# A change to a kernel

A Trainium2 kernel in raw Bass. Each change is traced through the code before it is run; then its result is given, and at the end why.

## The inputs

From the reference program:

~~~python
kernel_name = 'mk_adj_ffn_d2_adj_r2_e361f4'
~~~

The reference program's inputs, by name, type and shape:

~~~text
x: float32 [4096, 128]
adj: int32 [4096, 4096]
L0_gnn_Wq: float32 [128, 128]
L0_gnn_Wk: float32 [128, 128]
L0_ffn_ln_w: float32 [128]
L0_ffn_ln_b: float32 [128]
L0_ffn_W: float32 [128, 128]
L0_ffn_b: float32 [128]
L1_gnn_Wq: float32 [128, 128]
L1_gnn_bq: float32 [128]
L1_gnn_Wk: float32 [128, 128]
L1_gnn_bk: float32 [128]
L1_gnn_Wv: float32 [128, 128]
L1_gnn_bv: float32 [128]
L1_ffn_W1: float32 [128, 512]
L1_ffn_b1: float32 [512]
L1_ffn_Wg: float32 [512, 8]
L1_ffn_bg: float32 [8]
L1_ffn_Wd: float32 [8, 512, 128]
L1_ffn_bd: float32 [8, 128]
~~~

## The kernel

This version passes the check below. Parts that the changes do not touch are left out, as marked.

~~~python
from contextlib import ExitStack
import concourse.bass as bass
from concourse import mybir
F32 = mybir.dt.float32
F16 = mybir.dt.float16
BF16 = mybir.dt.bfloat16
I32 = mybir.dt.int32
ALU = mybir.AluOpType
ACT = mybir.ActivationFunctionType
AX = mybir.AxisListType
ds = bass.ds
P = 128
N = 4096
D = 128
T = N // P
CHUNK = 512
CHUNKS = N // CHUNK
TPC = CHUNK // P
STEPS = T // 2
ADJ = 4
STEPS_KERNEL = 30
HID = 512
HC = HID // P
E = 8
LN_EPS = 1e-5
COS_EPS = 1e-4
X_PARTS = 4
UNIT = 64.0
SHIFT = 3.5
S_MAX = 7.25
REGION = N
ROW = 2 * D + 4
TAG, GATE = 2 * D, 2 * D + 1
# ... lines 34 to 40 stand in the diff
BLANKS = 8
EARLY = {"ident": D, "wkq_t": 2 * D}
LATE = {"center": D, "unaug": D + 1, "unaug_t": D, "w_ffn_t": D, "wq1": D, "wk1": D, "wv1_t": D, "w1": HID, "lnw": 1,
        "lnb": 1, "bq1": 1, "b1": HC, "wg": HC * E, "bg": TPC * E, "ranks": TPC * E}
ROWS = {"last_row": D, "b_ffn": D, "bv1": D}
class Core:
    def __init__(self, nc, ctx, io):
        self.nc, self.ctx, self.io = nc, ctx, io
    def sb(self, name, shape, dt=F32, ctx=None):
        return (ctx or self.ctx).enter_context(self.nc.sbuf_tensor(name, shape, dt))
    def ps(self, name, shape, ctx):
        return ctx.enter_context(self.nc.psum_tensor(name, shape, F32))
    def sem(self, name, ctx):
# ... lines 54 to 106 left out
def normalise_a(k, adj, adj_in):
    nc, io = k.nc, k.io
    with ExitStack() as ctx:
# ... lines 110 to 114 left out
        p_ft = k.ps("a_p_ft", [P, TPC * P], ctx)
        p_kq = [k.ps(f"a_p_kq{i}", [P, TPC, 2 * D], ctx) for i in range(2)]
        p_t = k.ps("a_p_t", [P, 2, TPC * P], ctx)
        names = ("f_ready", "rows_hi", "rows_lo", "ft_ready", "ft_copied", "kq_ready", "squared", "rooted", "clamped",
# ... lines 119 to 125 left out
        def _(sp):
            x = io["x"].rearrange("(t p) d -> p t d", p=P)
            for i in range(X_PARTS):
                part = slice(T // X_PARTS * i, T // X_PARTS * (i + 1))
# ... lines 130 to 132 left out
            for to, of in ((k.late[:], io["late"]), (k.rows[:], io["rows"]), (k.wd[:], io["wd"])):
# ... lines 134 to 137 left out
        def _(dve):
# ... lines 139 to 156 left out
            def normalise(g, b):
                if past(g, 2):
                    dve.wait_ge(s["ft_ready"], g - 1)
# ... lines 160 to 164 left out
                last.then_inc(s["f_ready"], 1)
# ... lines 166 to 180 left out
            def lows(g):
                dve.wait_ge(s["hi_ready"], g + 1)
                for w, lo, hi in ((0, k.mov_lo, k.mov_hi), (1, k.sta_lo, k.sta_hi)):
                    last = nc.vector.tensor_tensor(lo[:, ds(CHUNK * g, CHUNK)], p_t[:, w, :],
                                                   hi[:, ds(CHUNK * g, CHUNK)], ALU.subtract)
# ... lines 186 to 200 left out
        def _(pool):
# ... lines 202 to 205 left out
            nc.gpsimd.iota(k.kth[:], [[1, TILES]], base=0, channel_multiplier=0, allow_small_or_imprecise_dtypes=True)
# ... lines 207 to 217 left out
        def _(act):
# ... lines 219 to 233 left out
            def slot(i, b):
# ... lines 235 to 238 left out
                if has(i, 0):
                    act.wait_ge(s["ft_ready"], i + 1)
                    nc.scalar.copy(f_t[b][:], p_ft[:]).then_inc(s["ft_copied"], 1)
# ... lines 242 to 245 left out
        def _(pe):
            pe.wait_ge(early_in, 16)
            def keys_queries(g, b):
                pe.wait_ge(s["f_ready"], g + 1)
                if past(g, 1):
                    pe.wait_ge(s["ft_copied"], g)
                for t in range(TPC):
                    last = nc.tensor.transpose(p_ft[:, P * t:P * t + P], f[b][:, t, :], k.ident[:])
                last.then_inc(s["ft_ready"], 1)
# ... lines 255 to 261 left out
            def turn(g):
# ... lines 263 to 265 left out
                for t in range(TPC):
                    for w in range(2):
                        last = nc.tensor.transpose(p_t[:, w, P * t:P * t + P], unit[:, 2 * t + w, :], k.ident[:])
# ... lines 269 to 275 left out
def attention(k, tag, adj, adj_in, adj_rows=None):
    nc = k.nc
    is_a = tag == "a_"
    RING = 4
    LAG = 3
    POOL_STEP = 3
    QUADS = STEPS // 4
    LEAVE, TO_ROWS, FINISH = 3, 5, 6
    adj_dram = k.io["adj_t"]
    with ExitStack() as ctx:
        prob = [k.sb(f"{tag}prob{i}", [P, 2 * CHUNK], F32, ctx) for i in range(RING)]
        hi = [k.sb(f"{tag}hi{i}", [P, 2 * CHUNK], F16, ctx) for i in range(RING)]
        lo = [k.sb(f"{tag}lo{i}", [P, 2 * CHUNK], F16, ctx) for i in range(RING)]
        gathered = k.sb(tag + "gathered", [P, CHUNK], F32, ctx)
        small = k.sb(tag + "small", [P, 6, TPC], F32, ctx)
        rows = k.sb(tag + "rows", [P, 4, TPC, D], F32, ctx)
# ... lines 292 to 294 left out
        names = ("s_ready", "exp_ready", "masked", "hi_ready", "lo_ready", "lo_pool_ready", "o_ready", "gathered_ready",
                 "r_ready", "post", "row_part", "x_done", *(("split", "split_bd") if is_a else ("elu_exp",)))
        s = {n: k.sem(tag + n, ctx) for n in names}
        x_stats = row_stats(k, tag, ctx)
        if not is_a:
            experts = Experts(k, ctx, x_stats, s, adj_rows, prob, rows, p_s, p_o, p_r)
# ... lines 301 to 314 left out
        def _(sp):
# ... lines 316 to 323 left out
            if not is_a:
                experts.sync(sp)
        @block.tensor
        def _(pe):
            def scores(c, q, st):
                f = QUADS * c + q
                if exists(4 * f + st - 2):
                    pe.wait_ge(s["exp_ready"], 4 * f + st - 1)
# ... lines 332 to 339 left out
            def values(c, par, q, st):
                wait_split(pe, QUADS * c + q, st)
                for j in range(2):
                    begin = isinstance(q, int) and q == 0 and st == 0 and j == 0
                    end = isinstance(q, int) and q == QUADS - 1 and st == 3 and j == 1
                    part = slice(CHUNK * j, CHUNK * j + CHUNK)
                    v_hi, v_lo = (m[:, ds(2 * (4 * q + st) + j, 1), :] for m in (k.row_hi, k.row_lo))
                    nc.tensor.matmul(p_o[par][:], v_hi, hi[st][:, part], start=begin, stop=False, skip_group_check=True)
                    nc.tensor.matmul(p_o[par][:], v_hi, lo[st][:, part], start=False, stop=False, skip_group_check=True)
                    last = nc.tensor.matmul(p_o[par][:], v_lo, hi[st][:, part], start=False, stop=end,
                                            skip_group_check=True)
                last.then_inc(s["o_ready"], 1)
            def to_rows(c):
# ... lines 353 to 355 left out
                for t in range(TPC):
                    last = nc.tensor.matmul(p_r[:, t // 2, 129 * (t % 2):129 * (t % 2) + 129],
                                            gathered[:, P * t:P * t + P], (k.unaug if is_a else k.wv_aug)[:],
                                            start=True, stop=True)
                last.then_inc(s["r_ready"], 1)
            def steps(c, par, q):
                for st in range(4):
                    scores(c, q, st)
                    if st >= LAG:
                        if isinstance(q, int) and q == 0 and exists(c - 2):
                            pe.wait_ge(s["gathered_ready"], c - 1)
                        values(c, par, q, st - LAG)
                    elif not (isinstance(q, int) and q == 0):
                        values(c, par, q - 1, st - LAG + 4)
                    elif exists(c - 1):
                        values(c - 1, 1 - par, QUADS - 1, st - LAG + 4)
                    if isinstance(q, int) and 4 * q + st == TO_ROWS and exists(c - 1):
                        to_rows(c - 1)
            def chunk(c, par):
                steps(c, par, 0)
                steps(c, par, 1)
                with pe.Fori(2, QUADS) as q:
                    steps(c, par, q)
            chunk(0, 0)
            chunk(1, 1)
            with pe.Fori(1, CHUNKS // 2) as cc:
# ... lines 382 to 391 stand in the diff
                act.wait_ge(s["s_ready"], 4 * f + st + 1)
                if exists(f - 1):
                    wait_split(act, f - 1, st)
                nc.scalar.activation(prob[st][:], p_s[st % 2][:], ACT.Exp,
                                     bias=0.0 if is_a else k.shift[:, 0:1],
                                     scale=1.0 / UNIT ** 2 if is_a else k.g_unit[:, 0:1]).then_inc(s["exp_ready"], 1)
            def highs(f, st):
                act.wait_ge(s["masked"], 4 * f + st + 1)
                wait_used(act, f, st)
                nc.scalar.copy(hi[st][:], prob[st][:]).then_inc(s["hi_ready"], 1)
            def elu(c):
                act.wait_ge(s["row_part"], c + 1)
                nc.scalar.activation(rows[:, 2], rows[:, 1], ACT.Exp).then_inc(s["elu_exp"], 1)
            def chunk(c, first):
                for q in range(QUADS):
                    f = QUADS * c + q
                    for st in range(4):
# ... lines 409 to 411 left out
                        elif exists(f - 1):
                            highs(f - 1, 3)
                        if not is_a and not first and 4 * q + st == FINISH + 5:
                            elu(c - 1)
            peeled(act, CHUNKS, chunk)
            highs(QUADS * CHUNKS - 1, 3)
            if not is_a:
                experts.scalar(act, elu)
        @block.gpsimd
        def _(pool):
            def lows(f):
                pool.wait_ge(s["hi_ready"], 4 * f + POOL_STEP + 1)
                wait_used(pool, f, POOL_STEP)
                nc.gpsimd.tensor_tensor(lo[POOL_STEP][:], prob[POOL_STEP][:], hi[POOL_STEP][:],
                                        ALU.subtract).then_inc(s["lo_pool_ready"], 1)
            def split_weights(c, part):
# ... lines 428 to 430 left out
                wd, wd_hi, wd_lo = eighths(flat, HC * E * D)
                w1, w1_hi, w1_lo = eighths((k.w1, k.w1_hi, k.w1_lo), HID)
                if part == 0:
                    nc.gpsimd.tensor_tensor(wd, wd, k.e_scale[:, 1:2].broadcast_to([P, HC * E * D // CHUNKS]),
# ... lines 435 to 437 left out
                elif part == 1:
                    pool.wait_ge(s["split"], 4 * c + 2)
                    nc.gpsimd.tensor_copy(wd_hi, wd).then_inc(s["split"], 1)
                    nc.gpsimd.tensor_copy(w1_hi, w1).then_inc(s["split"], 1)
                elif part == 2:
                    pool.wait_ge(s["split"], 4 * c + 4)
                    nc.gpsimd.tensor_tensor(wd_lo, wd, wd_hi, ALU.subtract)
                    nc.gpsimd.tensor_tensor(w1_lo, w1, w1_hi, ALU.subtract)
            def split_biases(part):
# ... lines 447 to 450 left out
                elif part < 3:
# ... lines 452 to 456 left out
            def chunk(c, first):
                for q in range(QUADS):
                    lows(QUADS * c + q)
                    if is_a:
                        split_weights(c, q)
                    if is_a and first:
# ... lines 463 to 466 left out
            if is_a:
                invert_rows(k, x_stats, pool, CHUNKS - 1)
            else:
                experts.gpsimd(pool, 2 * STEPS * CHUNKS)
        @block.vector
        def _(dve):
            def mask(c, q, st):
                f = QUADS * c + q
                dve.wait_ge(s["exp_ready"], 4 * f + st + 1)
# ... lines 476 to 479 left out
            def lows(f, st):
# ... lines 481 to 484 left out
                nc.vector.tensor_tensor(lo[st][:], prob[st][:], hi[st][:], ALU.subtract).then_inc(s["lo_ready"], 1)
            def leave(c, par):
                dve.wait_ge(s["o_ready"], STEPS * (c + 1))
                if exists(c - 1):
                    dve.wait_ge(s["r_ready"], c)
                nc.vector.tensor_copy(gathered[:], p_o[par][:]).then_inc(s["gathered_ready"], 1)
            def tile(c, t):
                return k.x[:, ds(TPC * c + t, 1), :]
            def finish_a(c, part):
# ... lines 494 to 499 left out
                elif part == 1:
# ... lines 501 to 503 left out
                elif part == 2:
                    dve.wait_ge(s["row_part"], 7 * c + 4)
                    nc.vector.tensor_tensor(w_rstd, w, k.rstd[:, ds(TPC * c, TPC)], ALU.mult).then_inc(s["row_part"], 1)
                elif part == 3:
# ... lines 508 to 513 left out
                elif part == 4:
                    dve.wait_ge(s["row_part"], 7 * c + 7)
                    for t in range(TPC):
                        last = nc.vector.tensor_scalar(rows[:, 0, t, :], tile(c, t), x_factor[:, t:t + 1],
                                                       offset[:, t:t + 1], ALU.mult, ALU.add)
                    last.then_inc(s["x_done"], 1)
                elif part == 5:
                    dve.wait_ge(s["x_done"], c + 1)
                    for t in range(TPC):
                        last = nc.vector.scalar_tensor_tensor(tile(c, t), r_row[t], inv_den[:, t:t + 1],
                                                              rows[:, 0, t, :], ALU.mult, ALU.add)
                    last.then_inc(s["post"], 1)
                elif part == 6:
                    dve.wait_ge(s["post"], c + 1)
                    measure_rows(k, x_stats, c)
            def finish_b(c, part):
                some_den, inv_den = small[:, 0, :], small[:, 1, :]
                att, negative, expo, total = (rows[:, i] for i in range(4))
# ... lines 532 to 535 left out
                elif part == 1:
                    dve.wait_ge(s["x_done"], 5 * c + 1)
                    nc.vector.reciprocal(inv_den, some_den).then_inc(s["x_done"], 1)
                elif part == 2:
# ... lines 540 to 543 left out
                elif part == 3:
# ... lines 545 to 549 left out
                elif part == 4:
                    dve.wait_ge(s["x_done"], 5 * c + 3)
                    nc.vector.tensor_scalar(negative, att, 0.0, None, ALU.min).then_inc(s["row_part"], 1)
                elif part == 7:
                    dve.wait_ge(s["elu_exp"], c + 1)
                    nc.vector.scalar_tensor_tensor(total, att, 0.0, expo, ALU.max, ALU.add).then_inc(s["x_done"], 1)
                elif part == 8:
                    dve.wait_ge(s["x_done"], 5 * c + 4)
                    nc.vector.scalar_tensor_tensor(x, total, -1.0, x, ALU.add, ALU.add).then_inc(s["x_done"], 1)
                elif part == 9:
                    dve.wait_ge(s["x_done"], 5 * c + 5)
                    measure_rows(k, x_stats, c)
            finish = finish_a if is_a else finish_b
            def chunk(c, par):
                for q in range(QUADS):
                    for st in range(4):
                        mask(c, q, st)
                        if st > 0:
                            lows(QUADS * c + q, st - 1)
                        elif exists(QUADS * c + q - 1):
                            lows(QUADS * c + q - 1, 3)
                        if exists(c - 1):
                            if 4 * q + st == LEAVE:
                                leave(c - 1, 1 - par)
                            if 4 * q + st >= FINISH:
                                finish(c - 1, 4 * q + st - FINISH)
            chunk(0, 0)
            chunk(1, 1)
            with dve.Fori(1, CHUNKS // 2) as cc:
# ... lines 579 to 590 stand in the diff
        scaled = k.sb("w_scaled", [P, D], F32, ctx)
        row = k.sb("w_row", [1, 4, D], F32, ctx)
        m_qk = k.sb("w_m_qk", [P, D], F32, ctx)
        square = k.sb("w_square", [P, HID], F32, ctx)
        bound = k.sb("w_bound", [P, 2, HC], F32, ctx)
        own, every = (k.sb("w_" + n, [P, 4], F32, ctx) for n in ("own", "every"))
        p_w, p_bias, p_qk, p_bq, p_m, p_v, p_b = (k.ps("w_p_" + n, [P, D], ctx)
                                                  for n in ("w", "bias", "qk", "bq", "m", "v", "b"))
        names = ("scaled", "bias", "qk", "first", "second", "squared", "columns", "rooted", "bounds", "owned",
                 "all_ready", "e_scale")
        s = {n: k.sem("w_" + n, ctx) for n in names}
        wd = k.wd[:].rearrange("p c e d -> p (c e d)")
        wg = k.wg[:]
# ... lines 604 to 606 left out
        def _(dve):
# ... lines 608 to 610 left out
            nc.vector.tensor_reduce(own[:, 2:3], wg, AX.X, ALU.max, apply_absolute_value=True).then_inc(s["owned"], 1)
# ... lines 612 to 660 left out
        def _(act):
# ... lines 662 to 664 left out
            nc.scalar.activation(bound[:, 0, :], p_b[:, 0:HC], ACT.Sqrt, scale=float(D)).then_inc(s["rooted"], 1)
# ... lines 666 to 670 left out
        def _(pe):
# ... lines 672 to 678 left out
            for c in range(HC):
# ... lines 680 to 686 left out
def recurrence(k, x_stats):
# ... lines 688 to 694 left out
    with ExitStack() as ctx:
# ... lines 696 to 703 left out
        names = ("start_ready", "y_ready", "tanh_ready", "h_ready", "z_ready", "measured", "padded", "rstd_ready",
# ... lines 705 to 710 left out
        def _(sp):
            sp.dma_start(k.bd_parts[0:3, :], k.bd_three[:].rearrange("o i d -> o (i d)")).then_inc(k.blanked, 16)
            rows = k.sorted.rearrange("(n p) w -> p n w", p=P)
            each = E * REGION // P // BLANKS
            for i in range(BLANKS):
                last = each * (i + 1) + (1 if i == BLANKS - 1 else 0)
                sp.dma_start(rows[:, each * i:last, :], k.blank[:].unsqueeze(1).broadcast_to([P, last - each * i, ROW]))\
                    .then_inc(k.blanked, 16)
        @block.tensor
        def _(pe):
            def start(m):
                pe.wait_ge(s["start_ready"], m + 1)
                if m >= YB:
                    pe.wait_ge(s["h_ready"], m - YB + 1)
                nc.tensor.matmul(p_y[m % YB][:], k.ident[:], z_unit[m][:], start=True, stop=True).then_inc(s["y_ready"], 1)
            def turn(i, g, first):
# ... lines 727 to 733 left out
                for t in range(TPC):
                    last = nc.tensor.transpose(p_t[g % TB][:, P * t:P * t + P], z_unit[g][:, D * t:D * t + D], k.ident[:])
                last.then_inc(s["t_ready"], 1)
            def linear(n, g):
                pe.wait_ge(s["zt_ready"], n + 1)
                pe.wait_ge(s["h_ready"], n + G - YB + 1)
# ... lines 740 to 756 left out
        def _(act):
# ... lines 758 to 760 left out
            def silus(n, g):
                act.wait_ge(s["h_ready"], n + 1)
# ... lines 763 to 771 left out
            def leave(n, g):
                act.wait_ge(s["t_ready"], n + 1)
                nc.scalar.copy(z_t[g % R][:], p_t[g % TB][:]).then_inc(s["zt_ready"], 1)
            stages = ((0, tanhs), (1, silus), (UNIT_LAG, unit), (LEAVE_LAG, leave))
# ... lines 776 to 786 left out
        def _(dve):
# ... lines 788 to 791 left out
            def add_tanh(n, g):
                dve.wait_ge(s["tanh_ready"], n + 1)
                nc.vector.scalar_tensor_tensor(h[g % R][:], tanh[g % R][:], 0.01, p_y[g % YB][:], ALU.mult, ALU.add)\
                    .then_inc(s["h_ready"], 1)
# ... lines 796 to 820 left out
            for g in range(G):
                dve.wait_ge(s["y_ready"], ITEMS + g + 1)
                xr = k.x[:, TPC * g:TPC * g + TPC, :]
                nc.vector.tensor_tensor(xr, xr, tiles(p_y[g % YB]), ALU.add).then_inc(s["h_ready"], 1)
                dve.wait_ge(s["h_ready"], ITEMS + g + 1)
                measure_rows(k, x_stats, g)
        @block.gpsimd
        def _(pool):
# ... lines 829 to 835 left out
            def unit(n, g):
                pool.wait_ge(s["rstd_ready"], n + 1)
                own = slice(DVE_TILES[g], DVE_TILES[g] + POOL_TILES[g])
# ... lines 839 to 846 left out
def normalise_b(k, x_stats, adj, adj_in):
    nc = k.nc
    with ExitStack() as ctx:
# ... lines 850 to 855 left out
        p_ft = k.ps("n_p_ft", [P, TPC * P], ctx)
# ... lines 857 to 859 left out
        names = ("preset", "f_ready", "rows_hi", "rows_lo", "ft_ready", "ft_copied", "hi_ready", "lo_ready", "g_ready",
# ... lines 861 to 867 left out
        def _(dve):
            for i in range(2):
                nc.vector.memset(f[i][:, :, D - 1:D], 1.0).then_inc(s["preset"], 1)
            def slot(i, b):
                if has(i, 0):
                    if past(i, 2):
                        dve.wait_ge(s["ft_ready"], i - 1)
# ... lines 875 to 879 left out
                    last.then_inc(s["f_ready"], 1)
# ... lines 881 to 908 left out
        def _(act):
            def slot(i, b):
                if has(i, 0):
                    act.wait_ge(s["ft_ready"], i + 1)
# ... lines 913 to 915 left out
                    nc.scalar.copy(f_t[b][:], p_ft[:]).then_inc(s["ft_copied"], 1)
                    nc.scalar.copy(k.sta_hi[:, ds(CHUNK * i, CHUNK)], p_ft[:]).then_inc(s["hi_ready"], 1)
# ... lines 918 to 926 left out
        def _(pe):
            pe.wait_ge(s["preset"], 2)
            def slot(i, b):
                if has(i, 0):
                    pe.wait_ge(s["f_ready"], i + 1)
                    if past(i, 1):
                        pe.wait_ge(s["hi_ready"], i)
                    for t in range(TPC):
                        last = nc.tensor.transpose(p_ft[:, P * t:P * t + P], f[b][:, t, :], k.ident[:])
                    last.then_inc(s["ft_ready"], 1)
# ... lines 937 to 957 left out
def scale_queries(k):
    nc = k.nc
    with ExitStack() as ctx:
# ... lines 961 to 1005 left out
        def _(pe):
            def four(i, first):
                for b in range(4):
# ... lines 1009 to 1012 left out
                    for t in range(TPC):
                        last = nc.tensor.transpose(p_t[b][:, P * t:P * t + P], unit[b][:, t, :], k.ident[:])
                    last.then_inc(s["t_ready"], 1)
            peeled(pe, CHUNKS // 4, four)
def row_maxima(k):
    nc = k.nc
    LIFT = 384.0
    with ExitStack() as ctx:
# ... lines 1021 to 1034 left out
        TRANSFERS = CHUNKS * STEPS // 2
        def wide(eng):
            return eng.value_load(k.wide_scores[0:1, 0:1], min_val=0, max_val=1) > 0
        @block.sync
        def _(sp):
            with sp.If(wide(sp)):
# ... lines 1041 to 1044 left out
        def _(pe):
            with pe.If(wide(pe)):
                with pe.Fori(0, CHUNKS) as c:
                    q_hi, q_lo = (m[:, ds(CHUNK * c, CHUNK)] for m in (k.mov_hi, k.mov_lo))
                    with pe.Fori(0, STEPS) as st:
                        pe.wait_ge(s["s_free"], STEPS * c + st + 1)
# ... lines 1051 to 1057 left out
                    pe.wait_ge(s["run_step"], (2 * STEPS + 1) * (c + 1))
                    for t in range(TPC):
                        last = nc.tensor.transpose(p_t[:, P * t:P * t + P], run[:, P * t:P * t + P], k.ident[:])
                    last.then_inc(s["turned"], 1)
                    pe.wait_ge(s["unit_ready"], c + 1)
                    for t in range(TPC):
                        last = nc.tensor.transpose(p_q[:, P * t:P * t + P], unit[:, t, :], k.ident[:])
                    last.then_inc(s["q_turned"], 1)
        @block.scalar
        def _(act):
            with act.If(wide(act)):
                act.wait_ge(s["lift_set"], 1)
                nc.scalar.activation(lifted[:, 0:1], lift[:], ACT.Identity).then_inc(s["s_free"], 1)
                with act.Fori(0, CHUNKS) as c:
                    with act.Fori(0, STEPS) as st:
                        act.wait_ge(s["s_ready"], STEPS * c + st + 1)
                        act.wait_ge(s["s_free"], STEPS * c + st + 1)
                        act.wait_ge(s["adj_free"], STEPS * c + st + 1)
# ... lines 1076 to 1079 left out
        def _(dve):
            with dve.If(wide(dve)):
# ... lines 1082 to 1084 left out
                with dve.Fori(0, CHUNKS) as c:
                    nc.vector.memset(run[:], 0.0).then_inc(s["run_step"], 1)
                    with dve.Fori(0, STEPS // 2) as q:
                        for half in range(2):
                            n = STEPS * c + 2 * q + half
# ... lines 1090 to 1116 left out
class Experts:
    RING = 4
    def __init__(self, k, ctx, x_stats, attended, adj_rows, prob, rows, p_s, p_o, p_r):
        self.k, self.x_stats, self.attended = k, x_stats, attended
# ... lines 1121 to 1123 left out
        self.pack = [flat[:, width * c:width * c + width].rearrange("p (t w) -> p t w", w=ROW) for c in range(room)]
        self.pack += [k.sb(f"x_pack{c}", [P, TPC, ROW], F32, ctx) for c in range(room, CHUNKS)]
        self.f_hi = [k.mov_hi[:, CHUNK * i:CHUNK * i + CHUNK] for i in range(2)]
        self.f_lo = [k.mov_lo[:, CHUNK * i:CHUNK * i + CHUNK] for i in range(2)]
        self.hid = [[prob[2 * i + h // 2][:, CHUNK * (h % 2):CHUNK * (h % 2) + CHUNK] for h in range(HC)] for i in range(2)]
        self.hid_hi, self.hid_lo = ([[m[:, CHUNK * (HC * i + h):CHUNK * (HC * i + h + 1)] for h in range(HC)] for i in range(2)]
# ... lines 1130 to 1138 left out
        self.first = k.sb("x_first", [P, SETS, E], F32, ctx)
        self.taken = k.sb("x_taken", [P, SETS, E], F32, ctx)
        self.tall = k.sb("x_tall", [P, E, T // SETS], F32, ctx)
        self.count = k.sb("x_count", [P, 3, E], F32, ctx)
        self.prefix = k.sb("x_prefix", [P, E, E], F32, ctx)
        self.past_e = k.sb("x_past_e", [P, TILES, E], F32, ctx)
        self.past_n = k.sb("x_past_n", [P, TILES, E], F32, ctx)
        self.line = k.sb("x_line", [P, 5, TILES], F32, ctx)
        self.order, self.routed = (k.sb("x_" + n, [P, SETS * TILES], I32, ctx) for n in ("order", "routed"))
        self.got = [k.sb(f"x_got{i}", [P, TPC, ROW], F32, ctx) for i in range(self.RING)]
        self.done = [rows[:, i] for i in range(2)]
        self.to_row = [k.sb(f"x_to_row{i}", [P, TPC], I32, ctx) for i in range(2)]
        self.p_h = [p_s[h // 2][:, CHUNK * (h % 2):CHUNK * (h % 2) + CHUNK] for h in range(HC)]
        self.p_ft = [p[:] for p in p_o]
        self.p_y = [p_r[:, i, :].rearrange("p (t d) -> p t d", t=TPC) for i in range(2)]
        self.p_l = p_r[:, 0, 0:TPC * E].rearrange("p (t e) -> p t e", e=E)
        self.p_rank = p_r[:, 1, 0:(TPC + 1) * E].rearrange("p (t e) -> p t e", e=E)
        names = ("f_ready", "ft_ready", "ft_hi", "ft_lo", "h_ready", "gelu_ready", "l_ready", "logits", "shifts", "exps",
                 "choices", "choosing", "placing", "weighing", "x_copied", "rank_ready", "weighed", "taken", "table",
                 "hi_ready", "lo_ready", "y_ready", "done")
        self.s = {n: k.sem("x_" + n, ctx) for n in names}
        self.sent = [k.sem(f"x_sent{i}", ctx) for i in range(SETS)]
        self.got_in = [k.sem(f"x_got_in{i}", ctx) for i in range(self.RING)]
        self.stored = [k.sem(f"x_stored{i}", ctx) for i in range(2)]
    def stored_by(self, q):
        return 16 * sum(SPANS[q % 2:q + 1:2])
# ... lines 1165 to 1172 stand in the diff
                sp.wait_ge(s["done"], STARTS[q - ring + 1])
                sp.wait_ge(s["ft_ready"], CHUNKS + q - ring + 1)
            for t in range(SPANS[q]):
                j = STARTS[q] + t
                row = sp.value_load(self.routed[0:1, j:j + 1], min_val=0, max_val=E * REGION)
# ... lines 1178 to 1184 stand in the diff
                pe.wait_ge(s["f_ready"], n + 1)
                rows, count = self.pack[n], TPC
            else:
                q = n - CHUNKS
                pe.wait_ge(self.got_in[q % self.RING], self.got_by(q))
                rows, count = self.got[q % self.RING], SPANS[q]
            if n > 1:
                pe.wait_ge(s["ft_lo"], n - 1)
# ... lines 1193 to 1219 stand in the diff
            hot = self.one_hot[c % 2]
            for t in range(TPC + 1):
                if t < TPC:
                    nc.tensor.matmul(self.p_rank[:, t, :], k.before_row[:], hot[:, t, :], start=True, stop=(t == 0))
                for u in range(t):
                    last = nc.tensor.matmul(self.p_rank[:, t, :], k.ones_bf[:], hot[:, u, :], start=(t == TPC and u == 0),
                                            stop=(u == t - 1))
            last.then_inc(s["rank_ready"], 1)
        def products(q):
            own = [ds(pe.value_load(self.order[0:1, j:j + 1], min_val=0, max_val=(E - 1) * D), D)
                   for j in range(STARTS[q], STARTS[q + 1])]
            pe.wait_ge(s["lo_ready"], HC * (q + 1))
            if q > 1:
                pe.wait_ge(s["done"], STARTS[q - 1])
            if q == 0:
                pe.wait_ge(s["logits"], CHUNKS)
            if q == 1:
                pe.wait_ge(s["taken"], CHUNKS + 1)
            for t in range(SPANS[q]):
                out, tile = self.p_y[q % 2][:, t, :], slice(P * t, P * t + P)
                nc.tensor.matmul(out, k.ones_bf[0:3, :], k.bd_parts[0:3, own[t]], start=True, stop=False)
                for h in range(HC):
                    hi, lo = self.hid_hi[q % 2][h][:, tile], self.hid_lo[q % 2][h][:, tile]
                    w_hi, w_lo = (w[:, h, :, :].rearrange("p e d -> p (e d)")[:, own[t]] for w in (k.wd_hi, k.wd_lo))
                    nc.tensor.matmul(out, hi, w_hi, start=False, stop=False)
# ... lines 1245 to 1272 stand in the diff
            products(q)
    def scalar(self, act, elu):
        k, s, nc = self.k, self.s, self.k.nc
        def front(n):
            act.wait_ge(s["ft_ready"], n + 1)
            if n > 1:
                act.wait_ge(s["h_ready"], HC * (n - 1))
            wide = slice(0, P * (TPC if n < CHUNKS else SPANS[n - CHUNKS]))
            nc.scalar.copy(self.f_hi[n % 2][:, wide], self.p_ft[n % 2][:, wide]).then_inc(s["ft_hi"], 1)
        def gelu(n, h):
            act.wait_ge(s["h_ready"], HC * n + h + 1)
            if 1 < n < CHUNKS + 2:
                act.wait_ge(s["l_ready"], n - 1)
            elif n > 1:
                act.wait_ge(s["lo_ready"], HC * (n - 2 - CHUNKS) + h + 1)
            wide = slice(0, P * (TPC if n < CHUNKS else SPANS[n - CHUNKS]))
            nc.scalar.activation(self.hid[n % 2][h][:, wide], self.p_h[h][:, wide], ACT.Gelu, bias=k.b1[:, h:h + 1],
                                 scale=k.e_unit[:, 3:4]).then_inc(s["gelu_ready"], 1)
        def highs(q, h):
            n = CHUNKS + q
            act.wait_ge(s["gelu_ready"], HC * n + h + 1)
            if q > 1 and h == 0:
                act.wait_ge(s["y_ready"], q - 1)
            wide = slice(0, P * SPANS[q])
            nc.scalar.activation(self.hid_hi[q % 2][h][:, wide], self.hid[n % 2][h][:, wide], ACT.Copy,
                                 scale=k.e_scale[:, 0:1]).then_inc(s["hi_ready"], 1)
        def exps(c):
            act.wait_ge(s["shifts"], c + 1)
            if c > 0:
# ... lines 1302 to 1324 stand in the diff
            gelu(n, 3)
            highs(q, 2)
# ... lines 1327 to 1333 stand in the diff
        def wide(a):
            return a.unsqueeze(2).broadcast_to([P, TPC, E])
        def rows(c):
            dve.wait_ge(self.x_stats["inverting"], 3 * c + 3)
            for t in range(TPC):
                last = normalised(k, self.pack[c][:, t, 0:D], c, t)
            last.then_inc(s["f_ready"], 1)
        def rows_low(n):
            dve.wait_ge(s["ft_hi"], n + 1)
            if n > 1:
                dve.wait_ge(s["h_ready"], HC * (n - 1))
            some = slice(0, P * (TPC if n < CHUNKS else SPANS[n - CHUNKS]))
            nc.vector.tensor_tensor(self.f_lo[n % 2][:, some], self.p_ft[n % 2][:, some], self.f_hi[n % 2][:, some],
                                    ALU.subtract).then_inc(s["ft_lo"], 1)
        def choose(c):
            dve.wait_ge(s["l_ready"], c + 1)
            nc.vector.tensor_tensor(logit[:].rearrange("p t e -> p (t e)"), self.p_l.rearrange("p t e -> p (t e)"),
                                    k.bg, ALU.add).then_inc(s["logits"], 1)
            dve.wait_ge(s["logits"], c + 1)
# ... lines 1353 to 1356 left out
            nc.vector.tensor_tensor(self.shifted[c % 2][:], logit[:], wide(red[:, 0, :]), ALU.subtract).then_inc(s["shifts"], 1)
            nc.vector.tensor_tensor(chosen[:, 0], logit[:], wide(red[:, 0, :]), ALU.is_equal).then_inc(s["choosing"], 1)
            dve.wait_ge(s["choosing"], 4 * c + 2)
            nc.vector.tensor_tensor(chosen[:, 1], chosen[:, 0], k.ranks[:], ALU.mult).then_inc(s["choosing"], 1)
# ... lines 1361 to 1365 left out
            nc.vector.tensor_tensor(self.one_hot[c % 2][:], chosen[:, 1], wide(red[:, 1, :]), ALU.is_equal)\
# ... lines 1367 to 1380 left out
        def weigh(c):
# ... lines 1382 to 1386 left out
            nc.vector.tensor_copy(self.pack[c][:, :, TAG], k.tags[:, TPC * c:TPC * c + TPC])
            nc.vector.tensor_scalar(self.pack[c][:, :, GATE], red[:, 3, :], k.e_back[:, 0:1], None, ALU.mult)\
                .then_inc(s["weighed"], 1)
        def table(part):
            own = slice(TILES * part, TILES * part + TILES)
# ... lines 1392 to 1399 left out
            nc.vector.tensor_tensor(tall[:], count[:, 0, :].unsqueeze(2).broadcast_to([P, E, T // SETS]),
                                    line[:, 0, 0:T // SETS].unsqueeze(1).broadcast_to([P, E, T // SETS]), ALU.is_gt)\
# ... lines 1402 to 1410 left out
            nc.vector.tensor_tensor(past_e[:], count[:, 2, :].unsqueeze(1).broadcast_to([P, TILES, E]),
                                    k.kth[:].unsqueeze(2).broadcast_to([P, TILES, E]), ALU.is_le).then_inc(s["placing"], 1)
            dve.wait_ge(s["placing"], done + 7)
            nc.vector.tensor_reduce(line[:, 1, :], past_e[:], AX.X, ALU.add).then_inc(s["placing"], 1)
            nc.vector.tensor_tensor(past_n[:], past_e[:], count[:, 1, :].unsqueeze(1).broadcast_to([P, TILES, E]), ALU.mult)\
# ... lines 1416 to 1425 left out
            nc.vector.tensor_scalar(self.routed[:, own], line[:, 4, :], float(REGION // SETS * part), float(E * REGION),
                                    ALU.add, ALU.min).then_inc(s["table"], 1)
        def lows(q, h):
            n = CHUNKS + q
            dve.wait_ge(s["hi_ready"], HC * q + h + 1)
            some = slice(0, P * SPANS[q])
            nc.vector.scalar_tensor_tensor(self.hid_lo[q % 2][h][:, some], self.hid[n % 2][h][:, some], k.e_scale[:, 0:1],
                                           self.hid_hi[q % 2][h][:, some], ALU.mult, ALU.subtract).then_inc(s["lo_ready"], 1)
        def send_back(q):
            par, got = q % 2, self.got[q % self.RING]
            if q > 1:
                dve.wait_ge(self.stored[par], self.stored_by(q - 2))
            nc.vector.tensor_copy(self.to_row[par][:, 0:SPANS[q]], got[:, 0:SPANS[q], TAG])
            dve.wait_ge(s["y_ready"], q + 1)
# ... lines 1440 to 1455 stand in the diff
        for c in range(CHUNKS):
            nc.vector.memset(self.pack[c][:, :, GATE + 1:ROW], 0.0)
        for c in range(CHUNKS):
            if c + 2 < CHUNKS:
# ... lines 1460 to 1474 stand in the diff
            if 0 < q < GROUPS - 1:
                rows_low(CHUNKS + q + 1)
            lows(q, HC - 1)
            if q == 0:
                places(CHUNKS - 1)
                weigh(CHUNKS - 1)
                table(SETS - 1)
            if q > 0:
                send_back(q - 1)
        send_back(GROUPS - 1)
    TABLE = 12
    def placed(self, c):
        return 3 * c + self.TABLE * (c // HALF)
    def gpsimd(self, pool, masks):
        k, s, nc = self.k, self.s, self.k.nc
        def copy_x(c):
            nc.gpsimd.tensor_copy(self.pack[c][:, :, D:2 * D], k.x[:, TPC * c:TPC * c + TPC, :]).then_inc(s["x_copied"], 1)
        def send(c):
            pool.wait_ge(s["x_copied"], c + 1)
            pool.wait_ge(s["f_ready"], c + 1)
            pool.wait_ge(s["weighed"], c + 1)
            for t in range(TPC):
                nc.gpsimd.indirect_dma_start(k.sorted, bass.IndirectOffsetOnAxis(self.to_place[c][:, t:t + 1], 0),
                                             self.pack[c][:, t, :], None).then_inc(self.sent[c // HALF], 16)
        def store(q):
            par = q % 2
            for t in range(SPANS[q]):
                pool.wait_ge(s["done"], STARTS[q] + t + 1)
                nc.gpsimd.indirect_dma_start(k.io["out"], bass.IndirectOffsetOnAxis(self.to_row[par][:, t:t + 1], 0),
                                             self.done[par][:, t, :], None, bounds_check=N - 1, oob_is_err=False)\
                    .then_inc(self.stored[par], 16)
        pool.wait_ge(k.blanked, 16 * (BLANKS + 1))
        pool.wait_ge(self.attended["masked"], masks // 2)
        copy_x(0)
        copy_x(1)
        invert_rows(k, self.x_stats, pool, CHUNKS - 1)
        for c in range(CHUNKS):
            if c + 2 < CHUNKS:
                copy_x(c + 2)
            send(c)
        for q in range(GROUPS):
            store(q)
        for par in range(2):
            pool.wait_ge(self.stored[par], self.stored_by(GROUPS - 2 + par))
def build(nc, io):
    with ExitStack() as ctx:
        k = Core(nc, ctx, io)
        k.x = k.sb("x_rows", [P, T, D])
        k.row_hi, k.row_lo = (k.sb(n, [P, T, D], F16) for n in ("row_hi", "row_lo"))
        k.mov_hi, k.mov_lo = (k.sb(n, [P, N], F16) for n in ("mov_hi", "mov_lo"))
        k.sta_hi, k.sta_lo = (k.sb(n, [P, N], F16) for n in ("sta_hi", "sta_lo"))
        k.x_stats = k.sb("x_stats", [P, T // 2, 6])
        k.rstd, k.empty = (k.sb(n, [P, T]) for n in ("rstd", "empty"))
        k.early = k.sb("early", [P, sum(EARLY.values())])
        k.late = k.sb("late", [P, sum(LATE.values())])
        k.rows = k.sb("rows", [1, sum(ROWS.values())])
        packed = {}
        for tensor, widths in ((k.early, EARLY), (k.late, LATE), (k.rows, ROWS)):
            packed.update(columns(tensor, widths))
        k.ident, k.wkq_t, k.center, k.unaug, k.unaug_t = (packed[n] for n in ("ident", "wkq_t", "center", "unaug", "unaug_t"))
        k.w_ffn_t, k.wq1, k.wk1, k.wv1_t, k.w1 = (packed[n] for n in ("w_ffn_t", "wq1", "wk1", "wv1_t", "w1"))
        k.lnw, k.lnb, k.bq1, k.b1, k.wg, k.bg = (packed[n] for n in ("lnw", "lnb", "bq1", "b1", "wg", "bg"))
        k.last_row, k.b_ffn, k.bv1 = (packed[n] for n in ("last_row", "b_ffn", "bv1"))
        k.ranks = packed["ranks"].rearrange("p (t e) -> p t e", e=E)
# ... lines 1539 to 1552 left out
        k.w1_hi, k.w1_lo = (k.sb(n, [P, HID], F16) for n in ("w1_hi", "w1_lo"))
        k.wd_hi, k.wd_lo = (k.sb(n, [P, HC, E, D], F16) for n in ("wd_hi", "wd_lo"))
# ... lines 1555 to 1559 left out
        k.kth = k.sb("kth", [P, TILES])
        k.upto = k.sb("upto", [P, E, E])
        k.region = k.sb("region", [P, E])
        k.sorted = nc.dram_tensor("sorted_rows", (E * REGION + P, ROW), F32, kind="Internal").ap()
# ... lines 1564 to 1566 left out
        with ExitStack() as span:
            k.wd = k.sb("wd_raw", [P, HC, E, D], ctx=span)
# ... lines 1569 to 1583 left out
def kernel(**inputs):
# ... lines 1585 to 1592 left out
    parts = {
        "ident": eye, "wkq_t": np.concatenate([a["L0_gnn_Wk"].T, a["L0_gnn_Wq"].T], axis=1),
# ... lines 1595 to 1597 left out
        "bq1": a["L1_gnn_bq"].reshape(D, 1), "b1": a["L1_ffn_b1"].reshape(HC, P).T,
        "wg": a["L1_ffn_Wg"].reshape(HC, P, E).transpose(1, 0, 2).reshape(P, HC * E),
        "bg": np.broadcast_to(a["L1_ffn_bg"], (P, TPC, E)).reshape(P, TPC * E),
        "ranks": np.broadcast_to(np.arange(E, 0, -1, dtype=np.float32), (P, TPC, E)).reshape(P, TPC * E),
        "last_row": eye[D - 1:], "b_ffn": a["L0_ffn_b"].reshape(1, D), "bv1": a["L1_gnn_bv"].reshape(1, D),
    }
    early, late, rows = (np.concatenate([parts[n] for n in names], axis=1) for names in (EARLY, LATE, ROWS))
    arrays = {
        "x": a["x"], "early": early, "late": late, "rows": rows,
        "adj_t": a["adj"].reshape(CHUNKS, CHUNK, STEPS // 2, 2, 2, P).transpose(0, 2, 5, 3, 4, 1)
                         .reshape(CHUNKS * STEPS // 2, P, 2, 2 * CHUNK),
        "wd": a["L1_ffn_Wd"].reshape(E, HC, P, D).transpose(2, 1, 0, 3),
# ... lines 1610 to 1619 left out
~~~

## The check

Each version is built for the chip and then run in the instruction-level simulator with its race detector on. The run must end, and the outputs must be finite and agree with the reference within bounds. A version can fail by a data race, a semaphore race, a deadlock, NaN or inf, wrong values, a read of memory that it has not written, or a refusal by the build. The simulator fills memory that was never written with NaN and refuses most reads of bytes that still belong to an earlier tile.

## Change 1, to the kernel above

~~~diff
--- before.py
+++ after.py
@@ -34,7 +34,8 @@
 SETS = 2
 HALF = CHUNKS // SETS
 TILES = T // SETS + E - 1
-SPANS = [min(TPC, TILES - t) for t in range(0, TILES, TPC)] * SETS
+SPANS = [4, 4, 4, 4, 4, 3] + [4, 4, 4, 4, 4, 2, 1]
+FIRST_B = 6
 STARTS = [sum(SPANS[:q]) for q in range(len(SPANS) + 1)]
 GROUPS = len(SPANS)
 NOWHERE = 2.0 * N
@@ -382,10 +383,12 @@
                 chunk(2 * cc, 0)
                 chunk(2 * cc + 1, 1)
             for st in range(4 - LAG, 4):
+                if not is_a and st == 3:
+                    experts.first_rows(pe, STEPS * CHUNKS)
                 values(CHUNKS - 1, 1, QUADS - 1, st)
             to_rows(CHUNKS - 1)
             if not is_a:
-                experts.tensor(pe, STEPS * CHUNKS)
+                experts.tensor(pe)
         @block.scalar
         def _(act):
             def exps(f, st):
@@ -579,12 +582,12 @@
                 chunk(2 * cc, 0)
                 chunk(2 * cc + 1, 1)
             lows(QUADS * CHUNKS - 1, 3)
-            leave(CHUNKS - 1, 1)
             if is_a:
+                leave(CHUNKS - 1, 1)
                 for part in range(STEPS - FINISH):
                     finish(CHUNKS - 1, part)
             else:
-                experts.vector(dve, finish)
+                experts.vector(dve, leave, finish)
 def prepare_weights(k):
     nc = k.nc
     with ExitStack() as ctx:
@@ -1165,8 +1168,8 @@
     def sync(self, sp):
         k, s, ring = self.k, self.s, self.RING
         for q in range(GROUPS):
-            part = q // (GROUPS // SETS)
-            if q % (GROUPS // SETS) == 0:
+            part = 0 if q < FIRST_B else 1
+            if q in (0, FIRST_B):
                 sp.wait_ge(s["table"], part + 1)
                 sp.wait_ge(self.sent[part], 16 * T // SETS)
             if q >= ring:
@@ -1178,7 +1181,14 @@
                 sp.dma_start(self.got[q % ring][:, t, :], k.sorted[ds(row, P), :]).then_inc(self.got_in[q % ring], 16)
     def got_by(self, q):
         return 16 * sum(SPANS[q % self.RING:q + 1:self.RING])
-    def tensor(self, pe, steps):
+    def first_rows(self, pe, steps):
+        k, s, nc = self.k, self.s, self.k.nc
+        pe.wait_ge(s["f_ready"], 1)
+        for t in range(TPC):
+            last = nc.tensor.transpose(self.p_ft[0][:, P * t:P * t + P], self.pack[0][:, t, 0:D], k.ident[:])
+        last.then_inc(s["ft_ready"], 1)
+        pe.wait_ge(self.attended["exp_ready"], steps)
+    def tensor(self, pe):
         k, s, nc = self.k, self.s, self.k.nc
         def turn_rows(n):
             if n < CHUNKS:
@@ -1193,27 +1203,30 @@
             for t in range(count):
                 last = nc.tensor.transpose(self.p_ft[n % 2][:, P * t:P * t + P], rows[:, t, 0:D], k.ident[:])
             last.then_inc(s["ft_ready"], 1)
+        def layer(n, h):
+            if h == 0:
+                pe.wait_ge(s["ft_lo"], n + 1)
+            wide = slice(0, P * (TPC if n < CHUNKS else SPANS[n - CHUNKS]))
+            hi, lo, out = self.f_hi[n % 2][:, wide], self.f_lo[n % 2][:, wide], self.p_h[h][:, wide]
+            if n > 0:
+                pe.wait_ge(s["gelu_ready"], HC * (n - 1) + h + 1)
+            w_hi, w_lo = (w[:, P * h:P * h + P] for w in (k.w1_hi, k.w1_lo))
+            nc.tensor.matmul(out, w_hi, hi, start=True, stop=False)
+            nc.tensor.matmul(out, w_hi, lo, start=False, stop=False)
+            nc.tensor.matmul(out, w_lo, hi, start=False, stop=True).then_inc(s["h_ready"], 1)
         def hidden(n):
-            pe.wait_ge(s["ft_lo"], n + 1)
-            wide = slice(0, P * (TPC if n < CHUNKS else SPANS[n - CHUNKS]))
-            hi, lo = self.f_hi[n % 2][:, wide], self.f_lo[n % 2][:, wide]
             for h in range(HC):
-                if n > 0:
-                    pe.wait_ge(s["gelu_ready"], HC * (n - 1) + h + 1)
-                w_hi, w_lo = (w[:, P * h:P * h + P] for w in (k.w1_hi, k.w1_lo))
-                out = self.p_h[h][:, wide]
-                nc.tensor.matmul(out, w_hi, hi, start=True, stop=False)
-                nc.tensor.matmul(out, w_hi, lo, start=False, stop=False)
-                nc.tensor.matmul(out, w_lo, hi, start=False, stop=True).then_inc(s["h_ready"], 1)
-        def logits(c):
-            pe.wait_ge(s["gelu_ready"], HC * (c + 1))
-            if c > 0:
-                pe.wait_ge(s["logits"], c)
-            for t in range(TPC):
-                for h in range(HC):
-                    last = nc.tensor.matmul(self.p_l[:, t, :], self.hid[c % 2][h][:, P * t:P * t + P], k.wg[:, E * h:E * h + E],
-                                            start=(h == 0), stop=(h == HC - 1))
-            last.then_inc(s["l_ready"], 1)
+                layer(n, h)
+        def logits(c, t):
+            if t == 0:
+                pe.wait_ge(s["gelu_ready"], HC * (c + 1))
+                if c > 0:
+                    pe.wait_ge(s["logits"], c)
+            for h in range(HC):
+                last = nc.tensor.matmul(self.p_l[:, t, :], self.hid[c % 2][h][:, P * t:P * t + P], k.wg[:, E * h:E * h + E],
+                                        start=(h == 0), stop=(h == HC - 1))
+            if t == TPC - 1:
+                last.then_inc(s["l_ready"], 1)
         def ranks(c):
             pe.wait_ge(s["choices"], c + 1)
             pe.wait_ge(s["taken"], c + 1)
@@ -1245,28 +1258,27 @@
                     nc.tensor.matmul(out, hi, w_lo, start=False, stop=False)
                     last = nc.tensor.matmul(out, lo, w_hi, start=False, stop=(h == HC - 1))
             last.then_inc(s["y_ready"], 1)
-        turn_rows(0)
         turn_rows(1)
-        pe.wait_ge(self.attended["exp_ready"], steps)
         hidden(0)
         pe.wait_ge(self.attended["post"], CHUNKS)
-        for c in range(CHUNKS - 1):
-            turn_rows(c + 2)
-            hidden(c + 1)
-            if c > 0:
-                ranks(c - 1)
-            logits(c)
-        ranks(CHUNKS - 2)
-        logits(CHUNKS - 1)
-        turn_rows(CHUNKS + 1)
-        hidden(CHUNKS)
+        for c in range(CHUNKS):
+            if c + 2 < CHUNKS:
+                turn_rows(c + 2)
+            elif c == CHUNKS - 1:
+                turn_rows(CHUNKS)
+                turn_rows(CHUNKS + 1)
+            for i in range(TPC):
+                layer(c + 1, i)
+                logits(c, i)
+                if i == 1 and c > 0:
+                    ranks(c - 1)
         for q in range(GROUPS):
             if q + 1 < GROUPS:
                 hidden(CHUNKS + q + 1)
             if q == 0:
                 pe.wait_ge(s["table"], 1)
                 ranks(CHUNKS - 1)
-            if q == GROUPS // SETS:
+            if q == FIRST_B:
                 pe.wait_ge(s["table"], 2)
             if q + 2 < GROUPS:
                 turn_rows(CHUNKS + q + 2)
@@ -1302,23 +1314,28 @@
                 act.wait_ge(s["weighing"], 2 * c - 1)
             nc.scalar.activation(self.expo[:], self.shifted[c % 2][:], ACT.Exp).then_inc(s["exps"], 1)
         front(0)
-        elu(CHUNKS - 1)
-        front(1)
         for h in range(HC):
             gelu(0, h)
+            if h == 1:
+                front(1)
         for c in range(CHUNKS - 1):
             front(c + 2)
             if c > 0:
                 exps(c - 1)
             for h in range(HC):
                 gelu(c + 1, h)
+            if c == 1:
+                elu(CHUNKS - 1)
+        front(CHUNKS + 1)
         exps(CHUNKS - 2)
-        front(CHUNKS + 1)
+        gelu(CHUNKS, 0)
+        gelu(CHUNKS, 1)
         exps(CHUNKS - 1)
         for q in range(GROUPS):
             n = CHUNKS + q
-            gelu(n, 0)
-            gelu(n, 1)
+            if q > 0:
+                gelu(n, 0)
+                gelu(n, 1)
             highs(q, 0)
             gelu(n, 2)
             highs(q, 1)
@@ -1327,7 +1344,7 @@
             if 0 < q < GROUPS - 1:
                 front(n + 1)
             highs(q, 3)
-    def vector(self, dve, finish):
+    def vector(self, dve, leave, finish):
         k, s, nc = self.k, self.s, self.k.nc
         logit, expo, chosen, red, place = self.logit, self.expo, self.chosen, self.red, self.place
         tall, count, prefix, line, past_e, past_n = self.tall, self.count, self.prefix, self.line, self.past_e, self.past_n
@@ -1440,16 +1457,15 @@
             for t in range(SPANS[q]):
                 nc.vector.scalar_tensor_tensor(self.done[par][:, t, :], self.p_y[par][:, t, :], got[:, t, GATE:GATE + 1],
                                                got[:, t, D:2 * D], ALU.mult, ALU.add).then_inc(s["done"], 1)
+        rows(0)
+        rows(1)
         for part in range(SETS):
             nc.vector.tensor_scalar(self.first[:, part], k.region[:], float(REGION // SETS * part), None, ALU.add)
             last = nc.vector.tensor_scalar(self.taken[:, part], k.region[:], float(REGION // SETS * part), None, ALU.add)
         last.then_inc(s["taken"], 1)
-        rows(0)
-        for part in range(5):
-            finish(CHUNKS - 1, part)
-        rows(1)
+        leave(CHUNKS - 1, 1)
         rows_low(0)
-        for part in range(5, 10):
+        for part in range(3):
             finish(CHUNKS - 1, part)
         rows_low(1)
         rows(2)
@@ -1460,15 +1476,22 @@
                 rows_low(c + 2)
             if c + 3 < CHUNKS:
                 rows(c + 3)
+            if c == 0:
+                finish(CHUNKS - 1, 3)
+            elif c == 1:
+                finish(CHUNKS - 1, 4)
+            elif c == 2:
+                for part in range(7, 10):
+                    finish(CHUNKS - 1, part)
+            if c == CHUNKS - 1:
+                rows_low(CHUNKS)
+                rows_low(CHUNKS + 1)
             if c > 0:
                 places(c - 1)
                 weigh(c - 1)
-            if c == CHUNKS - 1:
-                rows_low(CHUNKS)
             if c % HALF == 0 and c > 0:
                 table(c // HALF - 1)
             choose(c)
-        rows_low(CHUNKS + 1)
         for q in range(GROUPS):
             for h in range(HC - 1):
                 lows(q, h)
~~~

### Trace

1. The diff, hunk by hunk.
 - `SPANS` goes from 12 to 13 entries; `FIRST_B = 6` is new; `STARTS` and `GROUPS` follow.
 - Attention PE tail: `experts.first_rows` runs before the last `values` step (`p_o[0]`, `f_ready`, `ft_ready`, `exp_ready`).
 - Attention DVE tail: `leave(7, 1)` moves into `experts.vector`.
 - `sync`: the set boundary sits at q = 6.
 - `tensor`: `layer`/`logits(c, t)` are interleaved, and `turn_rows(8)` and `turn_rows(9)` sit at c = 7.
 - The q loop tests `q == FIRST_B`.
 - `scalar`: `front(1)`, `elu`, `front(9)` and `gelu(8, 0..1)` move.
 - `vector`: `rows(0)`, `rows(1)`, `leave`, the finish parts, `rows_low(8)` and `rows_low(9)` move.
 - `gpsimd`, `stored_by` and `send_back` are not in the diff.

2. Spans. TILES = 16 + 7 = 23. Set A is 4·5+3 = 23 and set B is 4·5+2+1 = 23, so `STARTS[13]` = 46, which matches `routed` and `order` with SETS·TILES = 46 columns. `STARTS[6]` = 23 is where set B begins, so `FIRST_B` is right. No group exceeds TPC.

3. `first_rows`. It waits `f_ready >= 1`. DVE gives that in `rows(0)`, now ahead of `leave`. Does `rows(0)` need PE? It waits `inverting` >= 3; Pool and DVE supply the statistics, not the last `values`. `pack[0]` is carved from a left-out `flat`. Pool already writes pack[0] in `copy_x(0)` after `masked` reaches its total, and the last DVE `lows` that waits does so on highs that waited on all of these masks but the last. The target `p_ft[0]` is `p_o[0]`; chunk 7 accumulates in `p_o[1]`, a separate PSUM tensor. `leave(6)` read `p_o[0]` during chunk 7; the wait for it in `to_rows` is in left-out lines. Nothing printed shows a clash.

4. `hidden(0)` writes `p_h`, which is `p_s`. Its last reader is ACT `exps`; `pe.wait_ge(self.attended["exp_ready"], steps)` stands in `first_rows` with steps = 128. Closed. `gelu(0, h)` overwrites `prob[0..1]`; its `h_ready` passes through `ft_lo >= 1`, given by DVE after its last `lows`. Closed.

5. `leave(7, 1)` waits `o_ready` >= 128. PE reaches it once DVE has done `rows(0)`, which precedes it. `to_rows(7)` then proceeds, and after it `turn_rows(1)` with `f_ready >= 2`; `rows(1)` precedes `leave` too. No cycle.

6. PE waits `post >= 8` before `turn_rows(2)`. DVE runs finish parts 0 to 2, then `rows_low(1)`, then at c = 0 `rows_low(2)` before part 3. `rows_low(2)` needs `ft_hi` >= 3, so it needs `turn_rows(2)`. This is a cycle only if `post` is raised in part 3 instead of part 2 or earlier. Those lines are left out, so this stays open.

7. The middle trips. Trip c = 1: ACT does `front(3)`, `exps(0)`, `gelu(2, 0..3)`, `elu(7)`. DVE part 4 at c = 1 gives `row_part` = 8, needing only work already supplied. DVE `rows_low(4)` at c = 2 needs `front(4)`, which follows `elu(7)`; parts 7 to 9 then find `elu_exp` = 8. Pool's `invert_rows(7)` receives chunk 7's measurements after part 9, and `rows(7)` comes at c = 4. The interleaved `ranks(c-1)` uses `p_r[:, 1]` while the logits use `p_r[:, 0]`, and each logits tile closes its own group before the next. Closed.

8. Trip c = 7. `turn_rows(8)` needs `got_by(0)` = 64 and `ft_lo >= 7`; `turn_rows(9)` needs `got_by(1)` and `ft_lo >= 8`, given by `rows_low(7)` at c = 5. Table 0 is made at DVE c = 4, and `sent[0]` needs chunks 0 to 3 only. ACT `front(8)` sits before `gelu(7, ·)`; PE finished `layer(7, ·)` at c = 6 without that gelu, so PE reaches `turn_rows(8)`. `front(9)` waits `h_ready >= 32`, met by layer 7. DVE `rows_low(8)` and `rows_low(9)` follow. `layer(8, h)` waits `gelu_ready` >= 28+h+1, supplied by `gelu(7, h)`. Closed.

9. Group loop. `hidden(9)` for h = 2 waits `gelu_ready` >= 35; ACT reaches `gelu(8, 2)` after `exps(7)`, which needs `choose(7)`, which needs `logits(7, 3)`, already issued. Set B: DVE makes table 1 at q = 0; PE turns group 6 at q = 4. No cycle.

10. Parity of 13 groups. `store(q)` issues `SPANS[q]` scatters, each `.then_inc(self.stored[par], 16)` with par = q % 2. Even groups 0,2,4,6,8,10,12 have spans 4,4,4,4,4,4,1 = 25, so `stored[0]` ends at 400. Odd groups 1,3,5,7,9,11 have 4,4,3,4,4,2 = 21, so `stored[1]` ends at 336. `send_back(q)` waits `stored_by(q - 2)` on the same parity: at q = 12, 16·24 = 384 on `stored[0]`; at q = 11, 16·19 = 304 on `stored[1]`. Both are reachable.

11. Is Pool's closing wait also right? It reads `pool.wait_ge(self.stored[par], self.stored_by(GROUPS - 2 + par))`. With 12 groups, par 0 took q = 10 and par 1 took q = 11, so parities agreed. With 13:
 - par = 0: `stored_by(11)` = 16·sum(SPANS[1:12:2]) = 336, asked of `stored[0]`. It passes early, since `send_back(12)` had already waited for 384 before its `done`.
 - par = 1: `stored_by(12)` = 16·sum(SPANS[0:13:2]) = 400, asked of `stored[1]`, whose maximum is 336.
 No further increment of `stored[1]` is printed; `store` is its only source. Pool waits for ever. The Trainium skill's page on debugging hangs names an unsatisfiable semaphore wait as such a cause.

12. Could another failure come earlier? Steps 3 to 9 found no unordered pair of accesses in printed lines. The weak par = 0 wait is already satisfied by the chain through `done`, so different increments do not compete for it. Step 6 would, if it failed, also be a deadlock.

13. Weighing. The wait for 400 on a semaphore that ends at 336 fails on every schedule, after the computation itself has finished. A race hidden in left-out aliases is the main alternative. The forecast is a hang at the end of Pool's stream.

Verdict before the run: it deadlocks (chance of passing: 2 in 100).

### Result

The version deadlocked.

~~~text
DeadlockException: Deadlock detected!
simulate(): machine quiescent with 5 timeline(s) still parked — deadlock:
  The program has branches, so an instruction said to be still to come may never run.
  Core 0: PL is stuck at I-14119 (UnconditionalBranch, just after kernel.py:1526): x_stored1 (Sem252) is 336 and must be >= 400. Everything found on this core that adds to it has run; PL I-12781 (DMACopy, kernel.py:1526) is the last in program order.
  Core 0: PE is stuck at I-14124 (EventSemaphore, just after kernel.py:1259): barrier_Pool_Activation_PE_DVE_SP_release (Sem97) is 0 and must be >= 1. PL I-14131 (EventSemaphore) would add 4, but comes 3 instructions after I-14119, where PL is stuck.
  Core 0: SP is stuck at I-14128 (EventSemaphore, just after kernel.py:1181): barrier_Pool_Activation_PE_DVE_SP_release (Sem97) is 0 and must be >= 1. PL I-14131 (EventSemaphore) would add 4, but comes 3 instructions after I-14119, where PL is stuck.
  Core 0: DVE is stuck at I-14126 (EventSemaphore, just after kernel.py:1458): barrier_Pool_Activation_PE_DVE_SP_release (Sem97) is 0 and must be >= 1. PL I-14131 (EventSemaphore) would add 4, but comes 3 instructions after I-14119, where PL is stuck.
  Core 0: ACT is stuck at I-14122 (EventSemaphore, just after kernel.py:1309): barrier_Pool_Activation_PE_DVE_SP_release (Sem97) is 0 and must be >= 1. PL I-14131 (EventSemaphore) would add 4, but comes 3 instructions after I-14119, where PL is stuck.
~~~

## Trying a fix

Step 11 of the trace found this: the message's `x_stored1` at 336, asked for 400, is its par = 1 case of Pool's closing wait. The repair is to ask each semaphore for the total of its own parity's last group, whether `GROUPS` is odd or even.

~~~diff
--- before.py
+++ after.py
@@ -1538,6 +1538,6 @@
         for q in range(GROUPS):
             store(q)
-        for par in range(2):
-            pool.wait_ge(self.stored[par], self.stored_by(GROUPS - 2 + par))
+        for q in range(GROUPS - 2, GROUPS):
+            pool.wait_ge(self.stored[q % 2], self.stored_by(q))
 def build(nc, io):
     with ExitStack() as ctx:
~~~

The loop now asks `stored[1]` for `stored_by(11)` = 336 and `stored[0]` for `stored_by(12)` = 400, exactly what the scatters add, so Pool can end and release the barrier. Every other engine had already reached that barrier, so no second deadlock in the bodies is expected. No instruction count or space changes. What remains is wrong values, or a race through left-out lines that is reported only when the run ends; both are less likely. Chance of passing: 88 in 100.

The patched version passed the check.

The run confirms that Pool's stream now ends and that the outputs agree; the patched version was not run on a chip. The patch cures the fault: each semaphore is asked for its own groups' total, and group 12's scatter is now waited for too. It gives up no part of the change. `send_back` and `store` already pair index and group by parity, so no other printed place needs mending.

## Why change 1 failed

The rule, from the code, is that a wait must not ask more than its semaphore's total. `stored_by(q)` sums the spans of q's own parity, so the closing line's `self.stored[par]` and `GROUPS - 2 + par` agree only when `GROUPS` is even, as the 12 entries of `SPANS` made it before. A chip would hang too (not run).

The trace in hindsight. Steps 10 and 11 decided it, and both hold. Step 6 left open whether `post` comes too late; the first run settles that, since Pool had issued its last store, which lies behind the PE wait on `post`. Steps 3 and 6 rested partly on left-out lines (the `flat` alias, the wait in `to_rows`, the place where `post` is raised); the patched version, which differs only in the closing wait, shows no failure there.

To carry over. When a change alters the number of groups, recheck every wait that pairs a semaphore index with a group index by parity, and compare the awaited value with that semaphore's own total. Unchanged lines outside the diff, such as a closing drain, need this as well.
